# A change to a kernel

A Trainium2 kernel in Tile. Each change is traced through the code before it is run; then its result is given, and at the end why.

## The inputs

From the reference program:

~~~python
kernel_name = 'mk_adj_seq_d4_adj_128_81ed70'
~~~

The reference program's inputs, by name, type and shape:

~~~text
x: float32 [16, 1024, 128]
adj: int32 [1024, 1024]
L0_gnn_Wq: float32 [128, 128]
L0_gnn_Wk: float32 [128, 128]
L0_gnn_Wv: float32 [128, 128]
L0_gnn_Wo: float32 [128, 128]
L0_gnn_bo: float32 [128]
L0_gnn_ln1_g: float32 [128]
L0_gnn_ln1_b: float32 [128]
L0_gnn_W1: float32 [128, 256]
L0_gnn_b1: float32 [256]
L0_gnn_W2: float32 [256, 128]
L0_gnn_b2: float32 [128]
L0_gnn_ln2_g: float32 [128]
L0_gnn_ln2_b: float32 [128]
L1_gnn_W: float32 [128, 128]
L1_gnn_a_src: float32 [128]
L1_gnn_a_dst: float32 [128]
L1_gnn_ln_gamma: float32 [128]
L1_gnn_ln_beta: float32 [128]
L2_gnn_Wq: float32 [128, 128]
L2_gnn_Wk: float32 [128, 128]
L2_gnn_Wv: float32 [128, 128]
L2_gnn_Wo: float32 [128, 128]
L2_gnn_bo: float32 [128]
L2_gnn_ln1_g: float32 [128]
L2_gnn_ln1_b: float32 [128]
L2_gnn_W1: float32 [128, 256]
L2_gnn_b1: float32 [256]
L2_gnn_W2: float32 [256, 128]
L2_gnn_b2: float32 [128]
L2_gnn_ln2_g: float32 [128]
L2_gnn_ln2_b: float32 [128]
L3_gnn_Wq: float32 [128, 128]
L3_gnn_Wk: float32 [128, 128]
L3_gnn_Wv: float32 [128, 128]
L3_gnn_Wo: float32 [128, 128]
L3_gnn_bo: float32 [128]
L3_gnn_ln1_g: float32 [128]
L3_gnn_ln1_b: float32 [128]
L3_gnn_W1: float32 [128, 256]
L3_gnn_b1: float32 [256]
L3_gnn_W2: float32 [256, 128]
L3_gnn_b2: float32 [128]
L3_gnn_ln2_g: float32 [128]
L3_gnn_ln2_b: float32 [128]
~~~

## The kernel

This version passes the check below. Parts that the changes do not touch are left out, as marked.

~~~python
from contextlib import ExitStack
import numpy as np
import concourse.bacc as bacc
import concourse.bass as bass
import concourse.tile as tile
from concourse import mybir
from concourse._compat import with_exitstack
from concourse.bass_utils import run_bass_kernel_spmd
from concourse.masks import make_identity
F32 = mybir.dt.float32
BF16 = mybir.dt.bfloat16
I32 = mybir.dt.int32
AF = mybir.ActivationFunctionType
ALU = mybir.AluOpType
PSUM = bass.MemoryType.PSUM
DRAM = bass.MemoryType.DRAM
P = 128
D = 128
H = 8
HD = 16
# ... lines 21 to 27 left out
ATTN = ("Wq", "Wk", "Wv", "Wo", "bo", "ln1_g", "ln1_b", "W1", "b1", "W2", "b2", "ln2_g", "ln2_b")
GAT = ("W", "a_src", "a_dst", "ln_gamma", "ln_beta")
LAYERS = (("L0", ATTN), ("L1", GAT), ("L2", ATTN), ("L3", ATTN))
B = 16
N = 1024
T = N // P
GR = 2
G = B // GR
HF = 2
GH = G // HF
ROW = G * D
S = 4
J = P // 32
CAPS = (24, 16, 16) + 12 * (12,) + 15 * (8,) + 2 * (4,)
TOP = max(CAPS)
QUADS = TOP // S
ROUNDS = [[sum(CAPS[t * J + j] > S * r for j in range(J)) for r in range(QUADS)] for t in range(T)]
ROUNDS = [[n for n in ns if n] for ns in ROUNDS]
CHUNK = {}
# ... lines 47 to 51 left out
STEPS = 16
GRAPH_STEPS = 9
AHEAD = 3
LIMIT = 1e25
def rows_of(v, n=P):
    return bass.AP(tensor=v.tensor, offset=v.offset, ap=[[0, n], [1, v.shape[0]]])
@with_exitstack
def sparse_path(ctx: ExitStack, tc: tile.TileContext, a: dict, out: bass.AP, flag):
    nc = tc.nc
    const = ctx.enter_context(tc.tile_pool(name="const", bufs=1))
    dram = ctx.enter_context(tc.tile_pool(name="dram", bufs=1, space=DRAM))
    banks = ctx.enter_context(tc.tile_pool(name="banks", bufs=4, space=PSUM))
    ybanks = ctx.enter_context(tc.tile_pool(name="ybanks", bufs=2, space=PSUM))
    accs = ctx.enter_context(tc.tile_pool(name="accs", bufs=1, space=PSUM))
    def bank(shape):
        return banks.tile(shape, F32, tag="ps", name="ps")
    ident = const.tile([P, P], F32, name="ident")
    make_identity(nc, ident)
    centre = const.tile([P, P], F32, name="centre")
    nc.vector.tensor_scalar(centre, ident, 1.0 / D, None, ALU.subtract)
    rep = const.tile([P, J, S, 32], F32, name="rep")
    nc.gpsimd.memset(rep, 0.0)
    for j in range(J):
        q = slice(32 * j, 32 * j + 32)
        nc.vector.tensor_copy(
            rep[q, j], ident[q, q].rearrange("p (o n) -> p o n", o=1).to_broadcast([32, S, 32])
        )
    def rep_of(j, whole=False):
        q = slice(0, P) if whole else slice(32 * j, 32 * j + 32)
        return rep[q, j].rearrange("p s n -> p (s n)")
    power = const.tile([P, GH], F32, name="power")
# ... lines 83 to 215 stand in the diff
        nc.vector.tensor_reduce(m, rows, mybir.AxisListType.X, ALU.add)
        nc.vector.tensor_scalar(m, m, 1.0 / D, None, ALU.mult)
        nc.vector.tensor_tensor(
            rows, rows, m.rearrange("p (f o) -> p f o", o=1).to_broadcast([P, width // D, D]),
            ALU.subtract,
        )
    def load_weights(layer):
        t = wts.tile([P, 2 * D], F32, tag="Wkv", name="Wkv")
# ... lines 224 to 229 stand in the diff
                t = wts.tile([P, src.shape[1]], F32, tag=name, name=name)
                nc.sync.dma_start(t, src)
            elif name == "W2":
                t = wts.tile([P, F, D], F32, tag=name, name=name)
                nc.sync.dma_start(t, src.rearrange("(f p) d -> p f d", p=P))
            elif name == "b1":
                t = wts.tile([P, F], F32, tag=name, name=name)
                with nc.allow_non_contiguous_dma(reason="a bias, once"):
                    nc.sync.dma_start(t, src.rearrange("(f p) -> p f", p=P))
            elif name == "bo":
                t = wts.tile([P, D], F32, tag=name, name=name)
                nc.sync.dma_start(t, rows_of(src))
            elif layer == LAYERS[-1][0] and name.startswith("ln2"):
                t = const.tile([P, D], F32, name=name)
                nc.sync.dma_start(t, rows_of(src))
            elif name.startswith("ln") or name == "b2":
                t = wts.tile([P, 1], F32, tag=name, name=name)
                nc.sync.dma_start(t, src.rearrange("(p o) -> p o", o=1))
# ... lines 248 to 253 stand in the diff
        ps = bank([P, F])
        for f in range(F):
            nc.tensor.matmul(
                ps[:, f : f + 1], w[layer, "W1"][:, f * P : (f + 1) * P], w[layer, "b2"],
                start=True, stop=True,
# ... lines 259 to 295 stand in the diff
            width = 2 * ROW if names is ATTN else ROW + G
# ... lines 297 to 311 stand in the diff
                    nc.tensor.matmul(
                        ps[:, k, :], x[:, i + k, :], w[LAYERS[l][0], "Wkv"],
                        start=True, stop=True,
                    )
                nc.scalar.copy(
                    kv[:, :, i : i + 2, :].rearrange("p c g d -> p g c d"),
                    ps.rearrange("p g (c d) -> p g c d", d=D),
                )
                yield
            nc.sync.dma_start(
                table.rearrange("p (c x) -> p c x", c=2)[:, :, h * GH * D : (h + 1) * GH * D],
                kv.rearrange("p c g d -> p c (g d)"),
            )
            return
        kv = twos.tile([P, GH * D + GH], F32, tag="kv", name="kv")
        if h == 0:
            srcs[g, t] = const.tile([P, G], F32, name=f"src{g}{t}")
        for i in range(0, GH, 2):
            ps = bank([P, 2, D + 2])
            for k in range(2):
                nc.tensor.matmul(ps[:, k, :], x[:, i + k, :], wg, start=True, stop=True)
            nc.scalar.copy(
                kv[:, i * D : (i + 2) * D].rearrange("p (g d) -> p g d", d=D), ps[:, :, :D]
            )
            to = GH * D + i
            nc.scalar.copy(
                kv[:, to : to + 2].rearrange("p (g o) -> p g o", o=1), ps[:, :, D : D + 1]
            )
            at = h * GH + i
            nc.scalar.copy(
                srcs[g, t][:, at : at + 2].rearrange("p (g o) -> p g o", o=1), ps[:, :, D + 1 :]
            )
            yield
        nc.sync.dma_start(table[:, h * GH * D : (h + 1) * GH * D], kv[:, : GH * D])
        nc.sync.dma_start(table[:, ROW + h * GH : ROW + (h + 1) * GH], kv[:, GH * D :])
    def normed(y):
        z = twos.tile([P, GH, D], F32, tag="o", name="z")
        total = smalls.tile([P, GH], F32, tag="total", name="total")
        for i in range(GH):
            nc.scalar.activation(
                z[:, i, :], y[:, i, :], AF.Square, scale=D**-0.5, bias=root,
                accum_out=total[:, i : i + 1],
# ... lines 354 to 361 left out
    def turned(z, dst, gain=None, shift=None):
        ps = bank([P, GH, P])
        for i in range(GH):
            nc.tensor.transpose(ps[:, i, :], z[:, i, :], ident)
        if gain is None:
            nc.scalar.copy(dst, ps)
        else:
            nc.scalar.activation(dst, ps, AF.Identity, bias=shift, scale=gain)
    def over_graphs(v):
        return v.rearrange("p (o d) -> p o d", o=1).to_broadcast([P, GH, D])
    def finish(l, g, t, h, z, gain, shift):
        if l + 1 < len(LAYERS):
            xn = states.tile([P, GH, P], F32, tag="xT", name="xT")
# ... lines 375 to 378 left out
        o = twos.tile([P, GH, D], F32, tag="kv", name="outs")
        nc.gpsimd.tensor_tensor(o, z, over_graphs(gain), ALU.mult)
        nc.gpsimd.tensor_tensor(o, o, over_graphs(shift), ALU.add)
        nc.gpsimd.indirect_dma_start(
            out=out.rearrange("n (k c) -> (n k) c", k=GR * HF),
            out_offset=bass.IndirectOffsetOnAxis(ap=places[:, g, h, t : t + 1], axis=0),
            in_=o.rearrange("p g d -> p (g d)"), in_offset=None,
        )
    def attention_tail(l, g, t, h, o):
# ... lines 388 to 390 left out
        for _ in range(h):
            yield
        oT = twos.tile([P, GH, P], F32, tag="oT", name="oT")
        turned(o, oT)
        yield
        ps = ybanks.tile([P, GH, D], F32, tag="yps", name="yps")
        for i in range(GH):
            nc.tensor.matmul(ps[:, i, :], oT[:, i, :], p["Wo"], start=True, stop=False)
# ... lines 399 to 405 left out
        x1 = twos.tile([P, GH, P], F32, tag="oT", name="x1")
# ... lines 407 to 417 left out
        ps = ybanks.tile([P, GH, D], F32, tag="yps", name="yps")
# ... lines 419 to 425 left out
        yield
        z = yield from normed(ps)
        yield
        yield from finish(l, g, t, h, z, p["ln2_g"], p["ln2_b"])
    def graph_tail(l, g, t, h, o):
        for _ in range(h):
            yield
        ps = ybanks.tile([P, GH, D], F32, tag="yps", name="yps")
        for i in range(GH):
            nc.tensor.matmul(ps[:, i, :], xs[l, g, t][:, h, i, :], centre, start=True, stop=True)
        yield
        y = twos.tile([P, GH, D], F32, tag="y", name="y")
        nc.vector.tensor_tensor(y, o, ps, ALU.add)
        yield
# ... lines 440 to 458 stand in the diff
        many = 2 if LAYERS[l][1] is ATTN else J
        for r, n in enumerate(ROUNDS[t]):
            for j in range(0, n, many):
                parts.append((u, r, j, min(many, n - j)))
    es, prs, exs, qs, ofs, accums = {}, {}, {}, {}, {}, {}
    def is_attention(u):
        return LAYERS[units[u][0]][1] is ATTN
    def loaded(u):
        if u >= len(units):
# ... lines 468 to 473 stand in the diff
        )
    def queries(u):
        l, g, t = units[u]
        if not is_attention(u):
            ps = bank([P, J, G])
            for j in range(J):
                nc.tensor.matmul(ps[:, j, :], rep_of(j, True), srcs[g, t], start=True, stop=True)
            ofs[u] = smalls.tile([P, J, G], F32, tag="of", name="of")
            nc.scalar.copy(ofs[u], ps)
            return
        qs[u] = reps.tile([P, J, ROW], F32, tag="qr", name="qr")
        for h in range(HF):
            q = ones_.tile([P, GH * D], F32, tag="q", name="q")
            ps = bank([P, GH, D])
            for i in range(GH):
                nc.tensor.matmul(
                    ps[:, i, :], xs[l, g, t][:, h, i, :], w[LAYERS[l][0], "Wq"],
                    start=True, stop=True,
                )
            nc.scalar.copy(q, ps.rearrange("p g d -> p (g d)"))
            yield
            pss = []
            for j in range(J):
                ps = bank([P, GH * D])
                nc.tensor.matmul(ps, rep_of(j), q[32 * j : 32 * j + 32], start=True, stop=True)
                pss.append(ps)
            for j in range(J):
                nc.scalar.copy(qs[u][:, j, h * GH * D : (h + 1) * GH * D], pss[j])
            yield
    def gathered(i):
# ... lines 504 to 509 stand in the diff
        e = gather_buffer()
        es[i] = e[:, : many * width].rearrange("p (k c) -> p k c", k=many)
# ... lines 512 to 518 stand in the diff
        u, r, j, n = parts[i]
        prs[i] = [prods.tile([P, 2, ROW], F32, tag="pr", name="pr")]
        nc.vector.tensor_tensor(
            prs[i][0][:, :n, :], es[i][:, :n, :ROW], qs[u][:, j : j + n, :], ALU.mult
        )
    def exponentials(i):
        u, r, j, n = parts[i]
        t = units[u][2]
# ... lines 527 to 533 stand in the diff
            nc.vector.tensor_reduce(
                sc[:, :n, :], prs[i][0][:, :n, :].rearrange("p k (a d) -> p k a d", d=HD),
                mybir.AxisListType.X, ALU.add,
            )
            nc.scalar.activation(ex, sc[:, :n, :], AF.Exp, scale=1.0 / HD**0.5)
        else:
            nc.vector.tensor_tensor(
                sc[:, :n, :], es[i][:, :n, ROW:], ofs[u][:, j : j + n, :], ALU.add
            )
            nc.vector.scalar_tensor_tensor(
                sc[:, :n, :], sc[:, :n, :], SLOPE, sc[:, :n, :], ALU.mult, ALU.max
            )
            nc.scalar.activation(ex, sc[:, :n, :], AF.Exp)
    def weighted(i, k0):
        u, r, j, n = parts[i]
        t = units[u][2]
# ... lines 550 to 552 left out
        base, d = (ROW, HD) if is_attention(u) else (0, D)
        if not is_attention(u):
            prs.setdefault(i, []).append(prods.tile([P, 2, ROW], F32, tag="pr", name="pr"))
# ... lines 556 to 572 left out
            accums[u] = accs.tile([P, HF, GH * D], F32, tag="acc", name="acc")
        tiles = []
# ... lines 575 to 585 left out
    def divided(u):
        l, g, t = units[u]
        heads, d = (H, HD) if is_attention(u) else (1, D)
# ... lines 589 to 596 left out
        both = smalls.tile([P, 2, G * heads], F32, tag="both", name="both")
# ... lines 598 to 600 left out
        for h in range(HF):
            o = twos.tile([P, GH, D], F32, tag="o", name="o")
            nc.vector.tensor_tensor(
                o.rearrange("p g (a d) -> p (g a) d", d=d),
                accums[u][:, h, :].rearrange("p (a d) -> p a d", d=d),
                both[:, 1, h * GH * heads : (h + 1) * GH * heads]
                .rearrange("p (a o) -> p a o", o=1)
                .to_broadcast([P, GH * heads, d]),
                ALU.mult,
            )
            tails.append((attention_tail if heads > 1 else graph_tail)(l, g, t, h, o))
        n = G * heads
        nc.gpsimd.tensor_tensor(seen[:, :, :n], seen[:, :, :n], both, ALU.add)
    tails = []
    fronts = []
    slow = []
    def advance(gens):
        for gen in list(gens):
            if next(gen, "end") == "end":
                gens.remove(gen)
    pace = [0.0, 0.0]
    def others():
        pace[0] += pace[1]
# ... lines 624 to 643 stand in the diff
            here = i < len(parts)
            u = parts[i][0] if here else len(units)
            if here:
                l = units[u][0]
                if i and parts[i - 1][0] != u:
# ... lines 649 to 655 stand in the diff
                    exponentials(i)
            ends = i + 1 >= len(parts) or parts[i + 1][0] != u
            if i:
                weighted(i - 1, 0)
                if not is_attention(parts[i - 1][0]):
                    others()
# ... lines 662 to 669 stand in the diff
                for _ in closing:
                    pass
                closing = None
                passes = 3 if is_attention(u) else 4
                steps = STEPS if is_attention(parts[begun - 1][0]) else GRAPH_STEPS
# ... lines 675 to 683 stand in the diff
                    closing = divided(parts[i - 1][0])
                    next(closing)
            others()
            if ends:
                while fronts:
                    advance(fronts)
        while tails:
            advance(tails)
        for _ in closing:
            pass
        while tails:
            advance(tails)
    fine = smalls.tile([P, 2, G * H], F32, tag="both", name="fine")
    nc.vector.tensor_scalar(fine, seen, LIMIT, None, ALU.is_lt)
    counts = const.tile([P, 3], F32, name="counts")
    nc.vector.tensor_reduce(counts[:, 0:1], fine, mybir.AxisListType.XY, ALU.min)
    nc.vector.tensor_reduce(counts[:, 1:2], bad, mybir.AxisListType.X, ALU.max)
    nc.vector.tensor_scalar(counts[:, 2:3], counts[:, 0:1], -1.0, 1.0, ALU.mult, ALU.add)
    nc.vector.tensor_tensor(counts[:, 0:1], counts[:, 2:3], counts[:, 1:2], ALU.add)
    one = const.tile([P, 1], F32, name="one")
    nc.vector.memset(one, 1.0)
    ps = bank([1, 1])
# ... lines 706 to 708 left out
def dense_path(ctx: ExitStack, tc: tile.TileContext, a: dict, out: bass.AP):
    nc = tc.nc
    adj = a["adj"]
    x = a["x"].rearrange("n (b d) -> b n d", d=D)
    out = out.rearrange("n (b d) -> b n d", d=D)
    HS = 32
    G = 2
    J = H // G
    W = 512
    NW = N // W
    TW = W // P
    assert NW == 2
    const = ctx.enter_context(tc.tile_pool(name="const", bufs=1))
    two = ctx.enter_context(tc.tile_pool(name="two", bufs=2))
    nodes = ctx.enter_context(tc.tile_pool(name="nodes", bufs=4))
    one = ctx.enter_context(tc.tile_pool(name="one", bufs=1))
    probs = ctx.enter_context(tc.tile_pool(name="probs", bufs=4))
# ... lines 726 to 728 left out
    def bank(shape, dtype=F32):
        return sm.tile(shape, dtype, tag="sm", name="ps")
    def rows(v, n=P):
        return bass.AP(tensor=v.tensor, offset=v.offset, ap=[[0, n], [1, v.shape[0]]])
    def over_nodes(t):
        return t.rearrange("p (o d) -> p o d", o=1).to_broadcast([P, T, D])
    ident = const.tile([P, P], F32, name="ident")
# ... lines 736 to 755 left out
    for t in range(T):
        edges = probs.tile([P, N], I32, tag="p", name="edges")
# ... lines 758 to 760 left out
        ps = bank([P, T, P], BF16)
# ... lines 762 to 820 left out
    def attention(p, xr, i):
        top, val = tops[i % 2], vals[i % 2]
        xT = one.tile([P, N], F32, tag="xT", name="xT")
# ... lines 824 to 828 left out
        for g in range(G):
            for c in range(NW):
                cols = slice(c * W, (c + 1) * W)
# ... lines 832 to 852 left out
        for t in range(T):
            for g in range(G):
                so_far = small.tile([P, J], F32, tag="so_far", name="so_far")
                for c in range(NW):
                    cols = slice(c * W, (c + 1) * W)
                    s = [big.tile([P, 2, W], F32, tag="big", name="s") for _ in range(J // 2)]
                    for j in range(J):
                        part = slice(j * HS, (j + 1) * HS)
# ... lines 861 to 864 left out
                    for j in range(J):
                        at = j * HS + HD
                        last = c == NW - 1
                        nc.vector.tensor_tensor_reduce(
# ... lines 869 to 871 left out
                            accum_out=top[:, t, g, at : at + 1] if last else so_far[:, j : j + 1],
                        )
        for g in range(G):
            for c in range(NW):
                cols = slice(c * W, (c + 1) * W)
# ... lines 877 to 883 left out
        for g in range(G):
            for c in range(NW):
                cols = slice(c * W, (c + 1) * W)
                av = bank([P, W])
                e = {}
                def scores(t):
# ... lines 890 to 894 left out
                    for j in range(J):
                        part = slice(j * HS, (j + 1) * HS)
# ... lines 897 to 929 left out
        oT = one.tile([P, N], F32, tag="oT", name="oT")
# ... lines 931 to 942 left out
        x1 = one.tile([P, T, D], F32, tag="oT", name="x1")
# ... lines 944 to 948 left out
        for f in range(F):
            for c in range(NW):
                cols = slice(c * W, (c + 1) * W)
# ... lines 952 to 957 left out
        for c in range(NW):
            ps = bank([P, TW, D])
            for t in range(TW):
                at = (c * TW + t) * P
# ... lines 962 to 969 left out
        xn = nodes.tile([P, T, D], F32, tag="x", name="x")
        layer_norm(y, p["ln2_g"], p["ln2_b"], xn)
        return xn
    def graph_attention(p, xr, i):
        xT = one.tile([P, N], F32, tag="xT", name="xT")
        transposed(xr, xT)
        h = one.tile([P, T, D], F32, tag="o", name="h")
        hT = one.tile([P, N], F32, tag="oT", name="hT")
        to = one.tile([P, N], F32, tag="x1T", name="to")
        for c in range(NW):
            cols = slice(c * W, (c + 1) * W)
# ... lines 981 to 991 left out
            nc.tensor.matmul(ps, p["a_dst"], hT[:, cols], start=True, stop=True)
            nc.scalar.copy(to[:, cols], ps)
        ps = bank([P, T])
# ... lines 995 to 998 left out
        of = small.tile([P, T], F32, tag="of", name="of")
        nc.vector.tensor_copy(of, ps)
        y = one.tile([P, T, D], F32, tag="y", name="y")
        for t in range(T):
# ... lines 1003 to 1016 left out
            for c in range(NW):
                ps = bank([P, TW, P])
                for k in range(TW):
                    at = (c * TW + k) * P
# ... lines 1021 to 1032 left out
        xn = nodes.tile([P, T, D], F32, tag="x", name="x")
# ... lines 1034 to 1053 left out
def kernel(**inputs):
# ... lines 1055 to 1065 left out
    caps = np.repeat(np.array(CAPS, np.float32), 32).reshape(T, P).T
    given("caps", caps)
    out = nc.dram_tensor("out", [N, B * D], F32, kind="ExternalOutput").ap()
    with tile.TileContext(nc) as tc:
        with tc.tile_pool(name="last", bufs=1) as last:
# ... lines 1071 to 1077 left out
~~~

## The check

Each version is built for the chip and then run in the instruction-level simulator with its race detector on. The run must end, and the outputs must be finite and agree with the reference within bounds. A version can fail by a data race, a semaphore race, a deadlock, NaN or inf, wrong values, a read of memory that it has not written, or a refusal by the build. The simulator fills memory that was never written with NaN and refuses most reads of bytes that still belong to an earlier tile. Tile gives a tile its slot at its first write; tiles of one tag take their slots in the order in which the code first writes them, while other ready work may be reordered; a deadlock over slots is found when the kernel is built. The race detector takes semaphore waits and drains, with what follows from them, as order. Queue order serves between TensorE's matmuls and transposes, except in the row-tile case below; on another engine it does not order a compute instruction's write after an earlier compute instruction's read, whatever the distance. It also counts as data races, when nothing orders them, two engines on one PSUM bank and 32-partition quadrant, reads included; two matmuls from different row tiles of one tiling mode into one bank and quadrant; and two Pool instructions in which different Q7 cores both read or both write the same 16 partitions, the cores being counted from each operand's start partition. A wait on an engine's compute instruction covers its earlier compute instructions. Most reads of SBUF or PSUM bytes last written under another tensor's name are refused, padding included.

## Change 1, to the kernel above

~~~diff
--- before.py
+++ after.py
@@ -83,133 +83,211 @@
     nc.vector.memset(power, -0.5)
     root = const.tile([P, 1], F32, name="root")
     nc.vector.memset(root, (EPS / D) ** 0.5)
-    idx = const.tile([P, T, J, QUADS], I32, name="idx")
+    idx = const.tile([P, 2, T, J, QUADS], I32, name="idx")
     marks = const.tile([P, NC, 32], F32, name="marks")
     places = const.tile([P, GR, HF, T], I32, name="places")
     bad = const.tile([P, T], F32, name="bad")
     seen = const.tile([P, 2, G * H], F32, name="seen")
     nc.gpsimd.memset(seen, 0.0)
-    with ExitStack() as sc:
-        s1 = sc.enter_context(tc.tile_pool(name="s1", bufs=1))
-        s2 = sc.enter_context(tc.tile_pool(name="s2", bufs=2))
+    wts = ctx.enter_context(tc.tile_pool(name="wts", bufs=2))
+    states = ctx.enter_context(tc.tile_pool(name="states", bufs=2))
+    inputs = ctx.enter_context(tc.tile_pool(name="inputs", bufs=4))
+    gathers = ctx.enter_context(tc.tile_pool(name="gathers", bufs=AHEAD + 1))
+    reps = ctx.enter_context(tc.tile_pool(name="reps", bufs=2))
+    ones_ = ctx.enter_context(tc.tile_pool(name="ones_", bufs=1))
+    twos = ctx.enter_context(tc.tile_pool(name="twos", bufs=2))
+    exps = ctx.enter_context(tc.tile_pool(name="exps", bufs=2))
+    scratch = ctx.enter_context(ExitStack())
+    s1 = scratch.enter_context(tc.tile_pool(name="s1", bufs=1))
+    s3 = scratch.enter_context(tc.tile_pool(name="s3", bufs=3))
+    def gather_buffer():
+        return gathers.tile([P, max(4 * ROW, J * (ROW + G))], F32, tag="e", name="e")
+    def little(shape, tag, dtype=F32):
+        t = twos.tile([P, GH * D], F32, tag=tag, name="little")
+        n = int(np.prod(shape[1:]))
+        t = t[:, :n] if dtype == F32 else t.bitcast(dtype)[:, :n]
+        return t.rearrange("p (j k) -> p j k", k=shape[-1])
+    lists = little([P, T, TOP], "y")
+    val = little([P, J, QUADS], "y")
+    used = little([P, J, QUADS], "oT")
+    val_i = little([P, J, QUADS], "oT", I32)
+    part = little([P, J, QUADS], "o", I32)
+    mark32 = little([P, 1, 32], "o")
+    def fetch_edges(fetch):
+        edges = s3.tile([P, N], I32, tag="edges", name="edges")
+        fetch(edges)
+        return edges
+    def graph(wide):
+        def by_columns(t):
+            return fetch_edges(
+                lambda e: nc.sync.dma_start(e, a["adj"][t * P : (t + 1) * P, :])
+            )
+        ahead = [by_columns(t) for t in range(3)]
+        yield 0
+        iota, values, vs = wide[0][:, :N], wide[0][:, N : 2 * N], wide[0][:, 2 * N : 4 * N]
+        junk = wide[1][:, :N]
+        sel = wide[1][:T, N : 2 * N].rearrange("k (t n) -> k t n", n=P)
+        whole = wide[1][:, 2 * N : 3 * N].bitcast(I32)
+        nc.gpsimd.iota(whole, pattern=[[1, N]], base=0, channel_multiplier=0)
+        cols_i = s1.tile([P, 2, T], I32, name="cols_i")
+        nc.gpsimd.iota(cols_i[:, 0, :], pattern=[[0, T]], base=0, channel_multiplier=1)
+        nc.gpsimd.iota(cols_i[:, 1, :], pattern=[[1, T]], base=0, channel_multiplier=0)
+        nc.gpsimd.memset(lists, 0.0)
         caps = s1.tile([P, T], F32, name="caps")
-        nc.sync.dma_start(caps, a["caps"])
-        ones = s1.tile([P, P], F32, name="ones")
-        nc.vector.memset(ones, 1.0)
-        iota_i = s1.tile([P, N], I32, name="iota_i")
-        nc.gpsimd.iota(iota_i, pattern=[[1, N]], base=0, channel_multiplier=0)
-        iota = s1.tile([P, N], F32, name="iota")
-        nc.vector.tensor_copy(iota, iota_i)
-        nid_i = s1.tile([P, T], I32, name="nid_i")
-        nc.gpsimd.iota(nid_i, pattern=[[P, T]], base=0, channel_multiplier=1)
+        cols = s1.tile([P, 2, T], F32, name="cols")
         nid = s1.tile([P, T], F32, name="nid")
-        nc.vector.tensor_copy(nid, nid_i)
-        there = s1.tile([P, T, N], F32, name="there")
+        three = s1.tile([P, T, 3], BF16, name="three")
         deg = s1.tile([P, T], F32, name="deg")
         for t in range(T):
-            edges = s2.tile([P, N], I32, name="edges")
-            nc.sync.dma_start(edges, a["adj"][t * P : (t + 1) * P, :])
-            nc.vector.tensor_scalar(there[:, t, :], edges, 0.0, None, ALU.not_equal)
-            junk = s2.tile([P, N], F32, name="junk")
-            nc.scalar.activation(junk, there[:, t, :], AF.Copy, accum_out=deg[:, t : t + 1])
-        def over_partitions(col, use):
-            for c in range(2):
-                ps = bank([P, 4, P])
-                for k in range(4):
-                    diag = s2.tile([P, P], F32, name="diag")
-                    nc.vector.tensor_scalar(
-                        diag, ident, col[:, 4 * c + k : 4 * c + k + 1], None, ALU.mult
-                    )
-                    nc.tensor.matmul(ps[:, k, :], ones, diag, start=True, stop=True)
-                use(slice(512 * c, 512 * c + 512), ps.rearrange("p k n -> p (k n)"))
+            nc.vector.tensor_scalar(
+                junk, ahead[t], 0.0, 0.0, ALU.not_equal, ALU.add, accum_out=deg[:, t : t + 1]
+            )
+            if t + 3 < T:
+                ahead.append(by_columns(t + 3))
+            if t == 2:
+                nc.sync.dma_start(caps, a["caps"])
+                nc.vector.tensor_copy(cols, cols_i)
+                nc.vector.tensor_copy(iota, whole)
+                nc.vector.scalar_tensor_tensor(
+                    nid, cols[:, 1, :], float(P), cols[:, 0, :], ALU.mult, ALU.add
+                )
+                nc.vector.tensor_copy(
+                    sel,
+                    ident[:T, :T].rearrange("k (t o) -> k t o", o=1).to_broadcast([T, T, P]),
+                )
+                nc.vector.tensor_reduce(
+                    mark32.rearrange("p o i -> p (o i)"),
+                    ident.rearrange("p (s i) -> p i s", i=32),
+                    mybir.AxisListType.X, ALU.add,
+                )
+                for k in range(2):
+                    nc.vector.tensor_copy(three[:, :, k], cols[:, k, :])
+            yield 1
+        nc.vector.tensor_scalar(three[:, :, 2], deg, 255.0, None, ALU.min)
+        def over_partitions(col):
+            ps = bank([T, P])
+            nc.tensor.transpose(ps, col, ident)
+            turn = s1.tile([T, P], F32, tag="turn", name="turn")
+            nc.vector.tensor_copy(turn, ps)
+            dst = accs.tile([P, HF, GH * D], F32, tag="acc", name="acc")
+            dst = dst.rearrange("p h d -> p (h d)")
+            for t in range(T):
+                nc.tensor.matmul(
+                    dst[:, t * P : (t + 1) * P], sel[:, t, :], turn, start=True, stop=True
+                )
+            return dst
         key = s1.tile([P, T], F32, name="key")
         nc.vector.scalar_tensor_tensor(key, deg, float(N), nid, ALU.mult, ALU.subtract)
-        keys = s1.tile([P, N], F32, name="keys")
-        over_partitions(key, lambda cols, ps: nc.scalar.copy(keys[:, cols], ps))
+        keys = over_partitions(key)
         rank = s1.tile([P, T], F32, name="rank")
         for t in range(T):
-            junk = s2.tile([P, N], F32, name="junk")
             nc.vector.tensor_scalar(
                 junk, keys, key[:, t : t + 1], 0.0, ALU.is_gt, ALU.add,
                 accum_out=rank[:, t : t + 1],
             )
-        values = s1.tile([P, N], F32, name="values")
-        over_partitions(
-            rank,
-            lambda cols, ps: nc.vector.tensor_scalar(
-                values[:, cols], ps, -1.0, float(N), ALU.mult, ALU.add
-            ),
+            if t % 2:
+                yield 1
+        pack = s1.tile([P, T], F32, name="pack")
+        nc.vector.tensor_scalar(pack, nid, -1.0, float(2 * N * N + N), ALU.mult, ALU.add)
+        nc.vector.scalar_tensor_tensor(pack, rank, -2.0 * N, pack, ALU.mult, ALU.add)
+        perm = s1.tile([P, T, N], BF16, name="perm")
+        ids = bank([P, T, 3])
+        for t in range(T):
+            nc.vector.tensor_scalar(perm[:, t, :], iota, rank[:, t : t + 1], None, ALU.is_equal)
+            for q in range(T):
+                if t == 0 and q == 0:
+                    zeros = lists[:, 0, :].bitcast(BF16)[:, : T * 3]
+                    nc.tensor.matmul(
+                        ids.rearrange("p t k -> p (t k)"), perm[:, 0, :P], zeros,
+                        start=True, stop=False,
+                    )
+                nc.tensor.matmul(
+                    ids[:, q, :], perm[:, t, q * P : (q + 1) * P], three[:, t, :],
+                    start=False, stop=(t == T - 1 and q == T - 1),
+                )
+            if t == 0:
+                spread = over_partitions(pack)
+                nc.scalar.copy(values, spread)
+            yield 0
+        node = s1.tile([P, T], F32, name="node")
+        sorted_ = s1.tile([P, T, 3], F32, name="sorted")
+        nc.vector.tensor_copy(sorted_, ids)
+        nc.vector.scalar_tensor_tensor(
+            node, sorted_[:, :, 1], float(P), sorted_[:, :, 0], ALU.mult, ALU.add
         )
-        lists = s1.tile([P, T, TOP + 2], F32, name="lists")
-        nc.vector.tensor_copy(lists[:, :, TOP], nid)
-        nc.vector.tensor_copy(lists[:, :, TOP + 1], deg)
-        perm = s1.tile([P, T, N], F32, name="perm")
-        for t in range(T):
-            v = s2.tile([P, N], F32, name="v")
-            nc.vector.tensor_tensor(v, there[:, t, :], values, ALU.mult)
-            for k in range(0, TOP, 8):
-                nc.vector.max(lists[:, t, k : k + 8], v)
-                if k + 8 < TOP:
-                    w = s2.tile([P, N], F32, name="v")
-                    nc.vector.match_replace(w, lists[:, t, k : k + 8], v, 0.0)
-                    v = w
-            nc.vector.tensor_scalar(perm[:, t, :], iota, rank[:, t : t + 1], None, ALU.is_equal)
-        ps = bank([P, T, TOP + 2])
-        for q in range(T):
-            for t in range(T):
-                nc.tensor.matmul(
-                    ps[:, q, :], perm[:, t, q * P : (q + 1) * P], lists[:, t, :],
-                    start=(t == 0), stop=(t == T - 1),
-                )
-        sorted_ = s1.tile([P, T, TOP + 2], F32, name="sorted")
-        nc.scalar.copy(sorted_, ps)
+        node_i = s1.tile([P, T], I32, name="node_i")
+        nc.vector.tensor_copy(node_i, node)
+        ahead = []
+        def by_position(q):
+            return fetch_edges(lambda e: nc.gpsimd.indirect_dma_start(
+                out=e, out_offset=None, in_=a["adj"][:, :],
+                in_offset=bass.IndirectOffsetOnAxis(ap=node_i[:, q : q + 1], axis=0),
+            ))
+        ahead = [by_position(q) for q in range(3)]
         for g in range(GR):
             for h in range(HF):
                 nc.vector.tensor_scalar(
-                    places[:, g, h, :], sorted_[:, :, TOP], float(GR * HF), float(g * HF + h),
+                    places[:, g, h, :], node, float(GR * HF), float(g * HF + h),
                     ALU.mult, ALU.add,
                 )
         low = s1.tile([P, T], F32, name="low")
-        nc.vector.tensor_tensor(bad, sorted_[:, :, TOP + 1], caps, ALU.is_gt)
-        nc.vector.tensor_scalar(low, sorted_[:, :, TOP + 1], 1.0, None, ALU.is_lt)
+        nc.vector.tensor_tensor(bad, sorted_[:, :, 2], caps, ALU.is_gt)
+        nc.vector.tensor_scalar(low, sorted_[:, :, 2], 1.0, None, ALU.is_lt)
         nc.vector.tensor_tensor(bad, bad, low, ALU.add)
-        val = s1.tile([P, T, J, QUADS], F32, name="val")
-        for j in range(J):
-            ps = bank([P, T, TOP + 2])
-            nc.tensor.matmul(
-                ps.rearrange("p t k -> p (t k)"),
-                rep_of(j),
-                sorted_[32 * j : 32 * j + 32].rearrange("p t k -> p (t k)"),
-                start=True, stop=True,
-            )
+        yield 1
+        for q in range(T):
+            v = vs[:, :N]
+            nc.vector.scalar_tensor_tensor(v, ahead[q], 0.0, values, ALU.not_equal, ALU.mult)
+            if q + 3 < T:
+                ahead.append(by_position(q + 3))
+            top = -(-CAPS[q * J] // 8) * 8
+            for k in range(0, top, 8):
+                nc.vector.max(lists[:, q, k : k + 8], v)
+                if k + 8 < top:
+                    last, v = v, vs[:, N:] if k % 16 == 0 else vs[:, :N]
+                    nc.vector.match_replace(v, lists[:, q, k : k + 8], last, 0.0)
+                yield 1
+            if q == 0:
+                yield "placed"
+    def slots():
+        def spread(q):
+            ps = bank([P, J, TOP])
+            for j in range(J):
+                nc.tensor.matmul(
+                    ps[:, j, :], rep_of(j, True), lists[:, q, :], start=True, stop=True
+                )
+            return ps
+        ps = spread(0)
+        yield
+        for q in range(T):
             for s in range(S):
-                q = slice(32 * s, 32 * s + 32)
+                at = slice(32 * s, 32 * s + 32)
                 nc.vector.tensor_copy(
-                    val[q, :, j, :],
-                    ps[q, :, :TOP].rearrange("p t (k s) -> p t k s", s=S)[:, :, :, s],
-                )
-        mark32 = s1.tile([P, 1, 32], F32, name="mark32")
-        nc.vector.tensor_reduce(
-            mark32.rearrange("p o i -> p (o i)"), ident.rearrange("p (s i) -> p i s", i=32),
-            mybir.AxisListType.X, ALU.add,
-        )
-        used = s1.tile([P, T, J, QUADS], F32, name="used")
-        nc.vector.tensor_scalar(used, val, 0.0, None, ALU.is_gt)
-        for t in range(T):
-            for r, n in enumerate(ROUNDS[t]):
-                c = CHUNK[t, r, 0]
+                    val[at], ps[at].rearrange("p j (k s) -> p j k s", s=S)[:, :, :, s]
+                )
+            if q + 1 < T:
+                ps = spread(q + 1)
+            def flat(v):
+                return v.rearrange("p j k -> p (j k)")
+            nc.vector.tensor_copy(flat(val_i), flat(val))
+            for k, (by, op) in enumerate(
+                ((2 * N - 1, ALU.bitwise_and), (11, ALU.logical_shift_right))
+            ):
+                nc.vector.tensor_scalar(flat(part), flat(val_i), by, None, op)
+                nc.vector.tensor_scalar(
+                    flat(idx[:, k, q]), flat(part), -1.0, float(N), ALU.mult, ALU.add
+                )
+            nc.vector.tensor_scalar(flat(used), flat(val), 0.0, None, ALU.is_gt)
+            for r, n in enumerate(ROUNDS[q]):
+                c = CHUNK[q, r, 0]
                 nc.vector.tensor_tensor(
                     marks[:, c : c + n, :],
-                    used[:, t, :n, r : r + 1].to_broadcast([P, n, 32]),
+                    used[:, :n, r : r + 1].to_broadcast([P, n, 32]),
                     mark32.to_broadcast([P, n, 32]),
                     ALU.mult,
                 )
-        nc.vector.tensor_scalar(
-            idx.rearrange("p t j k -> p (t j k)"), val.rearrange("p t j k -> p (t j k)"),
-            -1.0, float(N), ALU.mult, ALU.add,
-        )
+            yield
     w = {}
-    wts = ctx.enter_context(tc.tile_pool(name="wts", bufs=2))
     def centred(t, width):
         m = wts.tile([P, width // D], F32, tag=f"mean{width // D}", name="mean")
         rows = t.rearrange("p (f d) -> p f d", d=D)
@@ -224,6 +302,7 @@
         nc.sync.dma_start(t[:, :D], a[f"{layer}_gnn_Wk"])
         nc.sync.dma_start(t[:, D:], a[f"{layer}_gnn_Wv"])
         w[layer, "Wkv"] = t
+        yield
         for name in ATTN:
             src = a[f"{layer}_gnn_{name}"]
             if name in ("Wq", "Wo", "W1"):
@@ -248,6 +327,7 @@
             else:
                 continue
             w[layer, name] = t
+        yield
         centred(w[layer, "Wo"], D)
         centred(w[layer, "bo"], D)
         centred(w[layer, "W2"].rearrange("p f d -> p (f d)"), F * D)
@@ -259,37 +339,27 @@
             )
         nc.vector.tensor_tensor(w[layer, "b1"], w[layer, "b1"], ps, ALU.subtract)
         nc.vector.tensor_tensor(w[layer, "ln1_b"], w[layer, "ln1_b"], w[layer, "b2"], ALU.add)
-    load_weights("L0")
-    for name in GAT[3:]:
-        t = const.tile([P, 1], F32, name=name)
-        nc.sync.dma_start(t, a[f"L1_gnn_{name}"].rearrange("(p o) -> p o", o=1))
-        w["L1", name] = t
     wg = const.tile([P, D + 2], F32, name="wg")
-    nc.sync.dma_start(wg[:, :D], a["L1_gnn_W"])
-    ends = const.tile([P, 2], F32, name="ends")
-    for k, name in enumerate(("a_dst", "a_src")):
-        nc.sync.dma_start(ends[:, k : k + 1], a[f"L1_gnn_{name}"].rearrange("(p o) -> p o", o=1))
-    ps = bank([P, P])
-    nc.tensor.transpose(ps, wg[:, :D], ident)
-    wgT = wts.tile([P, P], F32, tag="Wo", name="wgT")
-    nc.vector.tensor_copy(wgT, ps)
-    ps = bank([P, 2])
-    nc.tensor.matmul(ps, wgT, ends, start=True, stop=True)
-    nc.vector.tensor_copy(wg[:, D:], ps)
-    centred(wg[:, :D], D)
-    states = ctx.enter_context(tc.tile_pool(name="states", bufs=2))
-    inputs = ctx.enter_context(tc.tile_pool(name="inputs", bufs=4))
-    gathers = ctx.enter_context(tc.tile_pool(name="gathers", bufs=AHEAD + 1))
-    prods = ctx.enter_context(tc.tile_pool(name="prods", bufs=4))
-    reps = ctx.enter_context(tc.tile_pool(name="reps", bufs=2))
-    ones_ = ctx.enter_context(tc.tile_pool(name="ones_", bufs=1))
-    twos = ctx.enter_context(tc.tile_pool(name="twos", bufs=2))
-    smalls = ctx.enter_context(tc.tile_pool(name="smalls", bufs=3))
-    exps = ctx.enter_context(tc.tile_pool(name="exps", bufs=2))
-    def gather_buffer():
-        return gathers.tile([P, max(4 * ROW, J * (ROW + G))], F32, tag="e", name="e")
-    for _ in range(AHEAD + 1):
-        nc.gpsimd.memset(gather_buffer(), 0.0)
+    def load_graph_weights():
+        for name in GAT[3:]:
+            t = const.tile([P, 1], F32, name=name)
+            nc.sync.dma_start(t, a[f"L1_gnn_{name}"].rearrange("(p o) -> p o", o=1))
+            w["L1", name] = t
+        nc.sync.dma_start(wg[:, :D], a["L1_gnn_W"])
+        ends = const.tile([P, 2], F32, name="ends")
+        for k, name in enumerate(("a_dst", "a_src")):
+            nc.sync.dma_start(
+                ends[:, k : k + 1], a[f"L1_gnn_{name}"].rearrange("(p o) -> p o", o=1)
+            )
+        yield
+        ps = bank([P, P])
+        nc.tensor.transpose(ps, wg[:, :D], ident)
+        wgT = wts.tile([P, P], F32, tag="Wo", name="wgT")
+        nc.vector.tensor_copy(wgT, ps)
+        ps = bank([P, 2])
+        nc.tensor.matmul(ps, wgT, ends, start=True, stop=True)
+        nc.vector.tensor_copy(wg[:, D:], ps)
+        centred(wg[:, :D], D)
     tables = {}
     for l, (_, names) in enumerate(LAYERS):
         for g in range(GR):
@@ -297,15 +367,17 @@
             tables[l, g] = dram.tile([N, width], F32, name=f"table{l}{g}")
     kept = {
         (l, g): dram.tile([T, P, HF, GH * P], F32, name=f"kept{l}{g}")
-        for l in range(len(LAYERS)) for g in range(GR)
+        for l in range(1, len(LAYERS)) for g in range(GR)
     }
     xs = {}
     srcs = {}
-    def project(l, g, t, h, x):
-        nc.sync.dma_start(kept[l, g][t, :, h, :], x.rearrange("p g n -> p (g n)"))
+    def project(l, g, t, h, x, kv=None):
+        if l:
+            nc.sync.dma_start(kept[l, g][t, :, h, :], x.rearrange("p g n -> p (g n)"))
         table = tables[l, g][t * P : (t + 1) * P, :]
         if LAYERS[l][1] is ATTN:
-            kv = twos.tile([P, 2, GH, D], F32, tag="kv", name="kv")
+            if kv is None:
+                kv = twos.tile([P, 2, GH, D], F32, tag="kv", name="kv")
             for i in range(0, GH, 2):
                 ps = bank([P, 2, 2 * D])
                 for k in range(2):
@@ -440,19 +512,55 @@
         z = yield from normed(y)
         yield
         yield from finish(l, g, t, h, z, w["L1", "ln_gamma"], w["L1", "ln_beta"])
-    def first(g):
+    def natural(g, t, h, rows, kv=None):
+        xn = states.tile([P, GH, P], F32, tag="xT", name="xT")
+        turned(rows, xn)
+        yield
+        yield from project(0, g, t, h, xn, kv)
+    def columns(g, h, n=1):
+        at = (g * HF + h) * GH * D
+        return slice(at, at + n * GH * D)
+    def at_leisure(g):
+        def fetch(k):
+            rows = ones_.tile([P, GH, D], F32, tag="xg", name="xg")
+            if k < T * HF:
+                nc.sync.dma_start(
+                    rows.rearrange("p g d -> p (g d)"),
+                    a["x"][k // HF * P : (k // HF + 1) * P, columns(g, k % HF)],
+                )
+            return rows
+        rows = fetch(0)
+        yield
+        for k in range(T * HF):
+            steps = natural(g, k // HF, k % HF, rows)
+            next(steps)
+            rows = fetch(k + 1)
+            yield
+            yield from steps
+    def at_once(g):
+        spare = reps.tile([P, J, ROW], F32, tag="qr", name="spare")
+        def fetch(t):
+            if t < T:
+                nc.sync.dma_start(
+                    spare[:, t % J, :], a["x"][t * P : (t + 1) * P, columns(g, 0, HF)]
+                )
+        for t in range(3):
+            fetch(t)
+        yield
         for t in range(T):
+            fetch(t + 3)
+            rows = spare[:, t % J, :].rearrange("p (h g d) -> p h g d", h=HF, g=GH)
+            both = []
             for h in range(HF):
-                xg = ones_.tile([P, GH, D], F32, tag="xg", name="xg")
-                nc.gpsimd.indirect_dma_start(
-                    out=xg.rearrange("p g d -> p (g d)"), out_offset=None,
-                    in_=a["x"].rearrange("n (k c) -> (n k) c", k=GR * HF),
-                    in_offset=bass.IndirectOffsetOnAxis(ap=places[:, g, h, t : t + 1], axis=0),
-                )
-                xn = states.tile([P, GH, P], F32, tag="xT", name="xT")
-                turned(xg, xn)
+                kv = None
+                if h:
+                    kv = exponents()[:, : 2 * GH * D].rearrange("p (c g d) -> p c g d", c=2, g=GH)
+                both.append(natural(g, t, h, rows[:, h], kv))
+            while both:
+                advance(both)
                 yield
-                yield from project(0, g, t, h, xn)
+    def exponents():
+        return exps.tile([P, max(map(sum, ROUNDS)) * G * H], F32, tag="ex", name="ex")
     units = [(l, g, t) for l in range(len(LAYERS)) for g in range(GR) for t in range(T)]
     parts = []
     for u, (l, g, t) in enumerate(units):
@@ -468,6 +576,21 @@
             return
         l, g, t = units[u]
         xs[units[u]] = inputs.tile([P, HF, GH, P], F32, tag="x", name="x")
+        if l == 0:
+            for h in range(HF):
+                if u:
+                    rows = ones_.tile([P, GH, D], F32, tag="q", name="rows")
+                else:
+                    rows = states.tile([P, GH, D], F32, tag="xT", name="rows")
+                nc.gpsimd.indirect_dma_start(
+                    out=rows.rearrange("p g d -> p (g d)"), out_offset=None,
+                    in_=a["x"].rearrange("n (k c) -> (n k) c", k=GR * HF),
+                    in_offset=bass.IndirectOffsetOnAxis(ap=places[:, g, h, t : t + 1], axis=0),
+                )
+                yield
+                turned(rows, xs[units[u]][:, h])
+            yield
+            return
         nc.sync.dma_start(
             xs[units[u]].rearrange("p h g n -> p (h g n)"),
             kept[l, g][t].rearrange("p h c -> p (h c)"),
@@ -504,6 +627,9 @@
         if i >= len(parts):
             return
         u, r, j, n = parts[i]
+        if u == T:
+            while slow:
+                advance(slow)
         l, g, t = units[u]
         width = tables[l, g].shape[1]
         many = 2 if is_attention(u) else J
@@ -512,7 +638,9 @@
         for k in range(n):
             nc.gpsimd.indirect_dma_start(
                 out=es[i][:, k, :], out_offset=None, in_=tables[l, g][:, :],
-                in_offset=bass.IndirectOffsetOnAxis(ap=idx[:, t, j + k, r : r + 1], axis=0),
+                in_offset=bass.IndirectOffsetOnAxis(
+                    ap=idx[:, min(l, 1), t, j + k, r : r + 1], axis=0
+                ),
                 bounds_check=N - 1, oob_is_err=False,
             )
     def products(i):
@@ -527,7 +655,9 @@
         heads = H if is_attention(u) else 1
         sc = smalls.tile([P, es[i].shape[1], G * heads], F32, tag="sc", name="sc")
         if u not in exs:
-            exs[u] = exps.tile([P, max(map(sum, ROUNDS)), G * heads], F32, tag="ex", name="ex")
+            exs[u] = exponents()[:, : sum(ROUNDS[t]) * G * heads].rearrange(
+                "p (c a) -> p c a", a=G * heads
+            )
         c = CHUNK[t, r, j] - CHUNK[t, 0, 0]
         ex = exs[u][:, c : c + n, :]
         if is_attention(u):
@@ -624,20 +754,40 @@
         while pace[0] >= 1.0:
             advance(tails)
             pace[0] -= 1.0
-        if fronts:
-            advance(fronts)
-        elif slow:
-            advance(slow)
+        for gens in (fronts or slow,):
+            if gens and next(gens[0], "end") == "end":
+                gens.pop(0)
     with tc.manual_schedule():
-        for _ in first(0):
+        wide = [gather_buffer() for _ in range(AHEAD + 1)]
+        setup, entry, weights = graph(wide), at_once(0), load_weights("L0")
+        next(setup)
+        next(weights)
+        next(entry)
+        for e in wide[1::-1] + wide[2:]:
+            nc.gpsimd.memset(e, 0.0)
+        more = [weights, load_graph_weights()]
+        rest = slots()
+        for i, room in enumerate(setup):
+            if i == T:
+                for gen in more:
+                    next(gen)
+            if room == "placed":
+                for gen in (loaded(0), queries(0)):
+                    for _ in gen:
+                        next(entry, None)
+                next(rest)
+                next(rest)
+            elif room:
+                next(entry, None)
+        for _ in entry:
             pass
-        loaded(0)
-        loaded(1)
-        for _ in queries(0):
-            pass
-        slow.append(first(1))
+        scratch.close()
+        prods = ctx.enter_context(tc.tile_pool(name="prods", bufs=4))
+        smalls = ctx.enter_context(tc.tile_pool(name="smalls", bufs=3))
+        slow.append(at_leisure(1))
         for i in range(AHEAD):
             gathered(i)
+        fronts.extend([rest, loaded(1)] + more)
         closing = None
         begun = 0
         for i in range(len(parts) + 1):
@@ -649,7 +799,8 @@
                     begun = i
                     if units[u][1:] == (0, 1) and l + 1 < len(LAYERS):
                         if LAYERS[l + 1][1] is ATTN:
-                            load_weights(LAYERS[l + 1][0])
+                            for _ in load_weights(LAYERS[l + 1][0]):
+                                pass
                 if is_attention(u):
                     products(i)
                 else:
@@ -662,8 +813,6 @@
                     weighted(i - 1, 2)
                 gathered(i - 1 + AHEAD)
             others()
-            if here and is_attention(u):
-                exponentials(i)
             if closing is not None:
                 while tails:
                     advance(tails)
@@ -675,9 +824,14 @@
                 pace[:] = 0.0, steps / (passes * sum(part[0] == u for part in parts) - 1)
             if here and u + 1 < len(units):
                 if i == begun + 1:
-                    loaded(u + 2)
                     fronts.append(queries(u + 1))
+                    fronts.append(loaded(u + 2))
+                    if units[u + 2 : u + 3] and units[u + 2][0]:
+                        for _ in fronts.pop():
+                            pass
             others()
+            if here and is_attention(u):
+                exponentials(i)
             if i:
                 summed(i - 1)
                 if parts[i - 1][0] != u:
~~~

### Trace

1. Diff inventory, in order.
   - `idx` gains a leading 2. Pools move up, and `scratch` (s1, s3) closes before `prods` and `smalls` open.
   - `little(...)` takes `twos` tags "y", "oT" and "o" for lists, val, used, val_i, part and mark32.
   - `graph(wide)` is a generator using the four `gathers` buffers as scratch; `over_partitions` writes the `accs` tile.
   - `slots()` fills `idx` and `marks` per q.
   - `load_weights` and `load_graph_weights` become generators. `kept` loses layer 0, and `project` takes an optional `kv`.
   - `natural`, `at_leisure` and `at_once` replace `first`. `at_once` uses `reps` "qr" and two `states` "xT" tiles per t.
   - `loaded` for layer 0 gathers rows into "xT" (u = 0) or `ones_` "q", then transposes.
   - `gathered` drains `slow` at u == T and picks `idx[:, min(l, 1)]`. `exps` becomes flat.
   - `others` advances only the first generator. The main loop interleaves setup, entry and weights, and `exponentials` moves later.

2. Sizes. ROW = 8*128 = 1024, so a gather buffer is max(4096, 4*1032) = 4128 floats. `wide[0][:, 2*N:4*N]` ends at 4096: in range. `lists` is 8*24 = 192 of 512 floats. The rounds of t = 0 are 4,4,4,3,1,1 = 17, so "ex" holds 17*64 = 1088 floats and the borrowed kv needs 1024. The `ids` region is 8*3 columns in one bank. `dst` is 1024 floats over two banks, and each 128-column matmul stays inside one. These close.

3. Do stale scratch numbers in "e" reach an exponential? `nc.gpsimd.memset(e, 0.0)` comes first, then `iota`, `values` (up to about 2.1 million) and `vs` overwrite columns 0 to 4095 of `wide[0]`. The first four parts are (r0,j0), (r0,j2), (r1,j0) and (r1,j2), each writing 2*2048 = 4096 columns except at out-of-range indices. Rounds 0 and 1 use eight neighbours of the 128 largest degrees. If those degrees are at least 8, every scratch column is overwritten; columns past 4096 keep the memset zeros. The caps suggest such degrees, but the input data are not printed, so this stays a small open risk.

4. `idx` encoding. pack = 2N*N + N - nid - 2N*rank = 2N(N - rank) + (N - nid). The low 11 bits give N - nid (1 to 1024) and the shift gives N - rank. `N - part` gives nid for k = 0 and rank for k = 1. Layer 0 tables are stored in natural order and later ones by position, matching `min(l, 1)`. Empty slots give N, beyond `bounds_check`. The values stay under 2^24, so fp32 is exact. Closed.

5. The `ids` accumulation. One start=True matmul over all 24 columns with a zero operand opens the bank, and every later one has start=False. `zeros` comes from `lists` after its memset. Closed.

6. Fronts: can `loaded(u+2)` and `queries(u+1)` collide on `ones_` "q" (one buffer)? `others` finishes the first generator before the second. Queries needs 5 nexts. The shortest unit (t = 7, caps 8,8,4,4) has 3 parts, giving 2 + 3 = 5 calls before `while fronts: advance(fronts)`. Queries is therefore finished by then. Unit 0 has 10 parts, about 30 calls, against 8 + 4 + 1 + 1 + 5 + 4 = 23. Closed.

7. Where is `entry` at "placed"? Each `natural` has four phases: (1) `turned` into xn, (2) i = 0 matmuls, (3) i = 2 matmuls, (4) the table DMA. `advance(both)` steps both halves, so one t costs 4 nexts. Truthy yields before "placed": 8 from degrees, 4 from ranks, 0 from perm (`yield 0`), 1 after `bad`, 3 from q = 0 (k = 0, 8, 16). The sum is 16, so t = 0..3 are complete and the next step is phase 1 of t = 4.

8. Code order around `loaded(0)`, with "xT" at bufs = 2:
   - rows0 gather ("xT" first write), yield;
   - entry phase 1: xn0, then xn1 ("xT" first writes);
   - `turned(rows0)`, then the rows1 gather ("xT" first write), yield;
   - entry phase 2: two "ps" tiles reading xn0 and xn1, columns 0-1;
   - `turned(rows1)`: one "ps" tile, first written by transposes of rows1, yield;
   - entry phase 3: two "ps" tiles reading xn0 and xn1, columns 2-3.

9. Does reordering free xn1? It needs rows0's slot. rows0's reader is `turned(rows0)`, whose bank comes after xn1's bank in tag order. Only xn1's copy is blocked, not the transposes that first write its bank. If ready work moves ahead, rows0 is read and released. This alone need not lock.

10. Does rows1 obtain a slot? By then the two slots hold xn0 and xn1. Either is released only after its phase 3 matmuls, `x[:, i + k, :]` with i = 2. Those matmuls first write "ps" tiles that follow the "ps" tile of `turned(rows1)` in the code. First writes of one tag keep code order, so phase 3 must follow the transposes of rows1, which need the rows1 gather, which needs the slot of xn0 or xn1. The circle is rows1 slot -> phase 3 matmul -> "ps" order -> rows1 transposes -> rows1 slot. Four banks do not help, since the order blocks rather than the count.

11. Could another release break it? Earlier xn tiles of t = 0..3 are already spent in the two-slot rotation. `project` at l = 0 skips the `kept` DMA, but phase 3 still reads xn. `h = 1` takes only its kv from `exps`; its xn is still "xT". Nothing printed separates the tags for u = 0: `rows = states.tile([P, GH, D], F32, tag="xT", name="rows")`.

12. Remaining: `spare` and qs[0] fill the two "qr" slots, and qs[1] comes after entry ends. The `at_leisure` "xg" tile is refetched after its transposes are emitted. Both close.

13. Weighing: the stale gather data of step 3 depends on the input and would come later. The slot circle of steps 8 to 10 is met during the build and follows from the stated slot order. The forecast is a deadlock over the "xT" slots, with some doubt about how the manual schedule places these writes.

Verdict before the run: it deadlocks (chance of passing: 35 in 100).

### Result

The version deadlocked.

~~~text
DeadlockException: Deadlock detected!
Tile rows_556 (needed by I-559, InstDMACopy from kernel.py::585) is waiting for a slot of tag 'xT' of pool 'states' (bufs=2); all of that tag's slots are held by xT_536, xT_543.
If the tiles on a line above must be live at the same time, raise bufs= for their tag or give some of them another tag.
  line 1223, in kernel: with tile.TileContext(nc) as tc:
~~~

## Trying a fix

Step 10 found it: `rows_556` is rows1 of `loaded(0)`, and `xT_536` and `xT_543` hold both "xT" slots. The rows need another tag; "q" already serves other units. Separately, `spread(q + 1)` reads `lists[:, 1, :]` before its maxima, so it moves past the yield.

~~~diff
--- before.py
+++ after.py
@@ -266,6 +266,4 @@
                     val[at], ps[at].rearrange("p j (k s) -> p j k s", s=S)[:, :, :, s]
                 )
-            if q + 1 < T:
-                ps = spread(q + 1)
             def flat(v):
                 return v.rearrange("p j k -> p (j k)")
@@ -288,4 +286,6 @@
                 )
             yield
+            if q + 1 < T:
+                ps = spread(q + 1)
     w = {}
     def centred(t, width):
@@ -579,8 +579,5 @@
         if l == 0:
             for h in range(HF):
-                if u:
-                    rows = ones_.tile([P, GH, D], F32, tag="q", name="rows")
-                else:
-                    rows = states.tile([P, GH, D], F32, tag="xT", name="rows")
+                rows = ones_.tile([P, GH, D], F32, tag="q", name="rows")
                 nc.gpsimd.indirect_dma_start(
                     out=rows.rearrange("p g d -> p (g d)"), out_offset=None,
~~~

With "q", rows1 waits only for the transposes of rows0, which come earlier in the code, and `queries(0)` takes the slot after rows1 is read. No tile is added. The later spreads run once `graph` has filled all of `lists`, and no bank stays held over a yield. The stale gather columns of step 3 and left-out lines remain a modest risk; a pass is likelier than not. Chance of passing: 80 in 100.

The patched version passed the check.

The run shows that no slot circle remains and that the values agree within bounds on this input; it was not run on a chip. No run tested the tag and the moved spread apart. The forecast's "no bank stays held over a yield" is false: `spread(0)` still holds one over the first yield. The tag cures the fault. That rows1's gather waits for rows0's transposes is not new: under "xT" the first write of `xn1`, which stands before it, already needed rows0's slot. By the same reasoning, driving `loaded(0)` without `next(entry, None)` would also break the circle, but that was not run.

## Why change 1 failed

Two statements of the check decide the case: a tile takes its slot at its first write, and first writes within one tag keep code order. The second makes the phase 3 matmuls stand behind rows1's transposes in "ps", although their data do not depend on them. Before the change, `first(0)` ran to its end ahead of `loaded(0)`, and `loaded` took nothing from "xT", so no row tile asked for a slot between an `xn` and its last read.

The second fault was found by reading, and no run reported it. It follows another rule: a read takes what the writes before it in the code left. Tile orders conflicting accesses as written and does not by itself make a read wait for a write that the code issues later. The second `next(rest)` issued `spread(1)` while `lists[:, 1, :]` held only its memset zeros, which are written bytes, so the check for a read of memory that it has not written could not show it. Before the change, every list was complete before the matmuls that spread them.

On a chip. The build stops while the instructions are being ordered, so no program exists and nothing reaches a chip.

The trace in hindsight. Steps 7, 8 and 10 decided it: 16 entry steps place phase 1 of t = 4 between the two gathers, and the holders in the message match. The message also bears out step 9: both `xn` got slots, so rows0 had been released.

Step 6 is false in "The shortest unit (t = 7, caps 8,8,4,4) has 3 parts": a graph unit at t = 7 has rounds 4 and 2 with `many` = 4, so 2 parts. Layer-0 `loaded` is queued only in attention units, so its closure stands. Step 1 is false in "using the four `gathers` buffers as scratch": `graph` is handed four but writes only `wide[0]` and `wide[1]`, and step 3 names only the first of these.

No step traced `spread(1)`. Step 3's doubt rested on a guess about degrees; the patched version keeps those lines and passed, which settles it for this input only.

To carry over. When two generators are interleaved and share the slots of one tag, write out the order of first writes and last reads at each `next`, including the order forced by a shared PSUM tag. Also check that data read early by a resumed generator has already been produced.
